# A change to a kernel

A Trainium2 kernel in raw Bass. Each change is traced through the code before it is run; then its result is given, and at the end why.

## The inputs

From the reference program:

~~~python
kernel_name = 'mk_gps_d1_gnn_r8_0c1124'
~~~

The reference program's inputs, by name, type and shape:

~~~text
x: float32 [2500, 512]
src: int32 [80000]
dst: int32 [80000]
L0_gnn_W_e: float32 [8, 512, 64]
L0_gnn_W_r: float32 [8, 512, 64]
L0_gnn_a: float32 [8, 320]
L0_mix_W_in: float32 [512, 512]
L0_mix_b_in: float32 [512]
L0_mix_Wq: float32 [64, 32]
L0_mix_Wk: float32 [64, 32]
L0_mix_Wv: float32 [64, 64]
L0_mix_W_out: float32 [512, 512]
L0_mix_b_out: float32 [512]
L0_ffn_gate_w: float32 [8, 512]
L0_ffn_w1: float32 [8, 256, 512]
L0_ffn_w2: float32 [8, 512, 256]
L0_ffn_w3: float32 [8, 256, 512]
L0_ffn_sw1: float32 [256, 512]
L0_ffn_sw2: float32 [512, 256]
~~~

## The kernel

This version passes the check below. Parts that the changes do not touch are left out, as marked.

~~~python
import concourse.bass as bass
from concourse import mybir
from contextlib import ExitStack
F32 = mybir.dt.float32
BF16 = mybir.dt.bfloat16
I32 = mybir.dt.int32
ALU = mybir.AluOpType
ACT = mybir.ActivationFunctionType
AX = mybir.AxisListType
N, E, F, HEADS, D = 2500, 80000, 512, 8, 64
SLICE, EXPERTS, INNER = 32, 8, 256
P = 128
L = 125
NB = N // L
KF = F // P
GROUP = 2
GE = GROUP * P
CHUNKS = P // HEADS
STRIP = P // KF
MAX_GROUPS = (E + NB * (GE - 1)) // GE
PIECE_GROUPS = -(-MAX_GROUPS // CHUNKS)
GROUPS = PIECE_GROUPS * CHUNKS
ST = GROUPS * GROUP
EP = ST * P
# ... lines 25 to 39 left out
R = D // KF
PARTS = 3
PART_LOADS = 4
EW = F + HEADS
BIG = 1e38
SMALLEST = 1e-15
def linker(eng, sem, base=0):
    count = [0]
    def link(ins):
        count[0] += 1
        ins.then_inc(sem, 1)
        eng.wait_ge(sem, base + count[0])
    link.count = count
    return link
# ... lines 54 to 66 left out
        "row": sb("iota_row", [P, P], F32), "col": sb("iota_col", [P, 1], F32),
        "rowb": sb("iota_row_bf", [P, P], BF16),
        "ident": sb("ident", [P, P], F32), "identb": sb("ident_bf", [P, P], BF16),
# ... lines 70 to 73 left out
def clear_semaphores(nc, sems):
    with nc.Block() as block:
        @block.gpsimd
        def _(pool):
# ... lines 78 to 84 stand in the diff
            return ctx.enter_context(nc.sbuf_tensor(name, shape, dt))
        def ps(name, shape):
            return ctx.enter_context(nc.psum_tensor(name, shape, F32))
        sems = []
        def sem(name):
            sems.append(ctx.enter_context(nc.semaphore(name)))
            return sems[-1]
        taken = [0]
        def of_space(size, dt=F32):
# ... lines 94 to 101 stand in the diff
        WIDE = ROW_SETS * P
        early = of_space(2 * EDGE_COLS + 3 * WIDE + WIDE // 2)
        src_i, dst_i = early[:, 0:EDGE_COLS].bitcast(I32), early[:, EDGE_COLS:2 * EDGE_COLS].bitcast(I32)
# ... lines 105 to 122 left out
        source_of = late[0:V_ROWS, 0:V_SETS * GE].bitcast(I32).rearrange("p (c x) -> p c x", c=V_SETS)
        w_out = late[:, :].rearrange("p (k f) -> p k f", k=KF)
        final = by_row[0]
        w_v = sb("w_v", [P, KF, F])
        qt_all, kt_all = sb("qt_all", [P, 2, N]), sb("kt_all", [P, 2, N])
# ... lines 128 to 134 stand in the diff
        w_node, term = sb("w_node", [P, KF, 2 * HEADS]), sb("term", [P, 3, KF, HEADS])
        stats, moments = sb("stats", [L, NB, 6]), sb("moments", [L, NB, 2])
        deviation, rstd = sb("deviation", [L, NB]), sb("rstd", [L, NB])
        xn, xn_t = [sb(f"xn{h}", [L, F]) for h in range(2)], [sb(f"xn_t{h}", [P, KF, L]) for h in range(2)]
# ... lines 139 to 151 left out
        parity_i, parity = sb("parity_i", [P, 1], I32), sb("parity", [P, 1])
# ... lines 153 to 157 left out
        v_end, v_start, shift, shift_step = sb("v_end", [P, NB]), sb("v_start", [P, NB]), sb("shift", [P, NB]), sb("shift_step", [P, NB])
        v_iota, row_iota = sb("v_iota", [P, V_SETS]), sb("row_iota", [P, ROW_SETS])
# ... lines 160 to 165 stand in the diff
        iotas_ready, consts_ready, ends_set, edges_in, zeroed = (sem(n) for n in ("iotas_ready", "consts_ready", "ends_set", "edges_in", "zeroed"))
        w_in_in, mix_in, w_r_in, w_e_in, a_in, w_out_in = (sem(n) for n in ("w_in_in", "mix_in", "w_r_in", "w_e_in", "a_in", "w_out_in"))
        X_PARTS = 4
        x_in = [sem(f"x_in{i}") for i in range(X_PARTS)]
        v_link, w_in_turned, w_in_kept, folded, fold_kept = (sem(n) for n in ("sort_v_link", "w_in_turned", "w_in_kept", "folded", "fold_kept"))
        product_set, term_set, weights_set, var_set, dev_set = (sem(n) for n in ("product_set", "term_set", "weights_set", "var_set", "dev_set"))
# ... lines 172 to 182 left out
        kxn_set, kxn_turned, kxn_kept, kv_done, kv_set, kvw_done, kvw_kept = (sem(n) for n in ("kxn_set", "kxn_turned", "kxn_kept", "kv_done", "kv_set", "kvw_done", "kvw_kept"))
        mix_done, mix_added = sem("mix_done"), sem("mix_added")
# ... lines 185 to 191 stand in the diff
            return ROW_SETS - 1 if m + ROW_BITS + 1 in (15, 16) else ROW_SETS
        def last_merge(m):
# ... lines 194 to 197 left out
        def _(sp):
            sp.dma_start(src_i, a["src"].rearrange("(p t) -> p t", t=EDGE_COLS)).then_inc(edges_in, 16)
            sp.dma_start(dst_i, a["dst"].rearrange("(p t) -> p t", t=EDGE_COLS)).then_inc(edges_in, 16)
            x_rows = a["x"].rearrange("(t p) f -> p t f", p=L)
# ... lines 202 to 207 stand in the diff
            for t in range(NB):
                sp.wait_ge(he_kept, t + 1)
                sp.dma_start(tab_e[cols(t), :], row_e[0:L, t % 2, :]).then_inc(rows_out[t % 2], 16)
                sp.wait_ge(u_set, t + 1)
                sp.dma_start(tab_v[cols(t), :], row_v[t % 2][0:L, :]).then_inc(rows_out[t % 2], 16)
                sp.wait_ge(part2_set, t + 1)
                sp.dma_start(tab_parts[cols(t), :], row_parts[t % 2].rearrange("p s c -> p (s c)")).then_inc(rows_out[t % 2], 16)
            sp.wait_ge(map_done, 1)
            sp.dma_start(merged[1:1 + EP, :].rearrange("(c v x) o -> v c (x o)", c=V_SETS, v=V_ROWS), merged_i[:, :, :]).then_inc(merged_out, 16)
            sp.dma_start(local_ids.rearrange("(c v) x -> v c x", c=V_SETS), local_b[:, :, :]).then_inc(merged_out, 16)
# ... lines 218 to 223 left out
            for i in range(PART_LOADS):
                sp.dma_start(parts[:, i * per:(i + 1) * per, :, :].rearrange("p b s c -> p b (s c)"),
                             tab_parts[i * per * L:(i + 1) * per * L, :].rearrange("(b p) c -> p b c", p=L)).then_inc(parts_in, 16)
            sp.wait_ge(parts_in, 16 * PART_LOADS)
        @block.gpsimd
        def _(pool):
            g_ = nc.gpsimd
            g_.memset(wqk2[:, :], 0.0)
            g_.memset(wv2[:, :], 0.0).then_inc(zeroed, 1)
            g_.iota(row[:, :], pattern=[[1, P]], base=0, channel_multiplier=0, allow_small_or_imprecise_dtypes=True).then_inc(iotas_ready, 1)
            g_.iota(col[:, :], pattern=[[1, 1]], base=0, channel_multiplier=1, allow_small_or_imprecise_dtypes=True).then_inc(iotas_ready, 1)
            g_.memset(ones[:, :], 1.0).then_inc(consts_ready, 1)
            g_.memset(eps[:, :], 1e-5)
            g_.iota(parity_i[:, :], pattern=[[1, 1]], base=0, channel_multiplier=1).then_inc(iotas_ready, 1)
            g_.iota(row_iota[:, :], pattern=[[P, ROW_SETS]], base=0, channel_multiplier=1, allow_small_or_imprecise_dtypes=True).then_inc(iotas_ready, 1)
            g_.iota(v_iota[:, :], pattern=[[V_ROWS, V_SETS]], base=0, channel_multiplier=1, allow_small_or_imprecise_dtypes=True).then_inc(iotas_ready, 1)
# ... lines 240 to 255 stand in the diff
            def in_place_order(one):
                return one.rearrange("p (h c r) -> p h c r", h=HEADS, c=KF)
            def square(t):
# ... lines 259 to 262 left out
                g_.tensor_tensor(in_place_order(squares[0:L, t % 2, :]), h_r, h_r, ALU.mult).then_inc(square_link, 1)
                pool.wait_ge(square_link, t + 2)
                flat = squares[0:L, t % 2, :].rearrange("p (h d) -> p h d", h=HEADS)
                g_.tensor_tensor(flat, flat, half_prd[0:L, :, :], ALU.mult).then_inc(squares_set, 1)
            def subtract(t, part):
                if part == 0:
# ... lines 269 to 271 left out
                    g_.tensor_tensor(rest[0:L, t % 2, :], row_v[t % 2][0:L, 0:F], row_parts[t % 2][:, 0, 0:F], ALU.subtract).then_inc(rest1_set, 1)
                else:
                    pool.wait_ge(part1_set, t + 1)
                    g_.tensor_tensor(rest[0:L, t % 2, :], rest[0:L, t % 2, :], row_parts[t % 2][:, 1, 0:F], ALU.subtract).then_inc(rest2_set, 1)
            for t in range(NB):
                square(t)
                subtract(t, 0)
                if t >= 1:
                    subtract(t - 1, 1)
            subtract(NB - 1, 1)
        @block.vector
        def _(dve):
            link = linker(dve, v_link)
            v = nc.vector
# ... lines 286 to 292 stand in the diff
            v.memset(rows[0][:, EDGE_COLS:WIDE], float(PAD_RECORD))
            v.memset(zeros[:, :], 0.0)
            v.memset(tail_count[:, 0:1], 0.0)
            v.tensor_copy(rowb[:, :], row[:, :])
            v.tensor_scalar(identb[:, :], row[:, :], col[:, 0:1], None, ALU.is_equal)
            v.tensor_scalar(tri[:, :], row[:, :], col[:, 0:1], None, ALU.is_gt)
            v.tensor_scalar(limit[:, :], row[:, 1:NB + 1], float(L * KEY), None, ALU.mult)
            v.tensor_scalar(first_head[:, :], row[0:1, :], float(SLICE), None, ALU.is_lt)
# ... lines 301 to 324 left out
            dve.sem_inc(rows_sorted, 1)
            def merge_lanes(m):
# ... lines 327 to 346 left out
                dve.sem_inc(lanes_sorted, 1)
            def merge_rows(m):
# ... lines 349 to 356 left out
                if not last_merge(m):
                    dve.sem_inc(rows_sorted, 1)
                else:
                    assert place[0] == 0
            def count_below():
# ... lines 362 to 365 left out
                v.tensor_reduce(below_sum[:, :, :], below[:, :, :, :], AX.X, ALU.add).then_inc(below_set, 1)
# ... lines 367 to 388 left out
            def picks():
# ... lines 390 to 397 left out
                dve.sem_inc(pick_set, 1)
            def split_keys():
                dve.wait_ge(keys_picked, 1)
                v.tensor_copy(group_block[:, :], block_row[0:1, :])
                v.tensor_copy(merged_i[:, 0:2, :], ps_mirror[0:V_ROWS, 0:2 * GE].rearrange("p (c x) -> p c x", c=2))
                v.tensor_copy(merged_i[:, 2, :], ps_plain[0:V_ROWS, 1024 - GE:1024])
                link(v.tensor_copy(key_i, ps_plain[:, 0:ST]))
                link(v.tensor_scalar(source_of[:, :, :], merged_i[:, :, :], KEY.bit_length() - 1, None, ALU.logical_shift_right))
                v.scalar_tensor_tensor(local_b[:, :, :], block_of[0:V_ROWS, :].unsqueeze(2).broadcast_to([V_ROWS, V_SETS, GE]), -float(L), source_of[:, :, :], ALU.mult, ALU.add)
                link(v.tensor_scalar(source_i, key_i, KEY.bit_length() - 1, None, ALU.logical_shift_right))
                v.tensor_scalar(edge["dst"][:, :], key_i, KEY - 1, None, ALU.bitwise_and)
                link(v.tensor_copy(source, source_i))
# ... lines 410 to 416 stand in the diff
                v.tensor_reduce(k_tops[:, :, t], kt_all[:, :, cols(t)], AX.X, ALU.max)
                link(v.tensor_reduce(q_max[:, :], q, AX.X, ALU.max))
                v.tensor_tensor(q_exp[:, :, :], q, q_max[:, :].unsqueeze(2).broadcast_to([L, HEADS, SLICE]), ALU.subtract).then_inc(q_shifted, 1)
            def node_terms(t):
                one_v, parts_u = row_v[t % 2], row_parts[t % 2]
                dve.wait_ge(squares_set, t + 1)
                link(v.tensor_reduce(square_sum[:, :], squares[0:L, t % 2, :].rearrange("p (h d) -> p h d", h=HEADS), AX.X, ALU.add))
                dve.sem_inc(squares_used, 1)
# ... lines 425 to 432 left out
            def soften_q(t):
# ... lines 434 to 438 left out
                v.tensor_tensor(q_soft[t % 2][:, :].rearrange("p (h s) -> p h s", h=HEADS), q_exp[:, :, :],
                                q_inv[:, :].unsqueeze(2).broadcast_to([L, HEADS, SLICE]), ALU.mult).then_inc(q_set, 1)
# ... lines 441 to 444 left out
            def half_merge(n):
                if n % 2 == 0:
# ... lines 447 to 468 stand in the diff
            for t in range(NB):
                if t + 1 < NB:
# ... lines 471 to 494 left out
            dve.wait_ge(kexp_set, X_PARTS)
            link(v.tensor_reduce(k_sum[:, :], kt_all[:, :, :], AX.X, ALU.add))
            link(v.reciprocal(k_inv[:, :], k_sum[:, :]))
            dve.wait_ge(kxn_added, NB)
            for g, acc in enumerate((ps_hr, ps_he)):
# ... lines 500 to 502 left out
            for g in range(2):
# ... lines 504 to 509 stand in the diff
        @block.tensor
        def _(pe):
            t_ = nc.tensor
            pe.wait_ge(consts_ready, 2)
            pe.wait_ge(w_in_in, 16)
            banks = (ps_xt, ps_qk, ps_hr, ps_he)
# ... lines 516 to 585 left out
            def turn_x(t):
# ... lines 587 to 589 left out
                for k in range(KF):
                    ins = t_.transpose(ps_xt[:, k * L:(k + 1) * L], xn[t % 2][:, k * P:(k + 1) * P], ident[0:L, 0:L])
                ins.then_inc(xt_done, 1)
            def turn_q(t):
                pe.wait_ge(q_set, t + 1)
                for g in range(2):
                    ins = t_.transpose(ps_sq[:, 256 + g * L:256 + (g + 1) * L], q_soft[t % 2][:, g * P:(g + 1) * P], ident[0:L, 0:L])
                ins.then_inc(qt_done, 1)
            for n in range(AHEAD):
# ... lines 599 to 612 stand in the diff
                    turn_q(t - 2)
# ... lines 614 to 620 stand in the diff
                elif t == MAP:
                    total_below()
# ... lines 623 to 626 left out
                if t == 0:
                    pe.wait_ge(weights_set, 1)
# ... lines 629 to 698 left out
                    ins = t_.matmul((ps_xt, ps_qk, ps_sq)[t % 3][0:L, :], qt_all[:, g, cols(t)], kvw[:, g, :], start=g == 0, stop=g == 1)
                ins.then_inc(mix_done, 1)
# ... lines 701 to 707 stand in the diff
                act.dma_start(wqk2[h * D:(h + 1) * D, (2 + h) * SLICE:(3 + h) * SLICE], a["L0_mix_Wk"]).then_inc(mix_in, 16)
                act.dma_start(wv2[h * D:(h + 1) * D, h * D:(h + 1) * D], a["L0_mix_Wv"]).then_inc(mix_in, 16)
# ... lines 710 to 717 stand in the diff
                act.wait_ge(w_in_turned, c + 1)
                sc.copy(w_in_t[:, c, :], banks[c][:, :]).then_inc(w_in_kept, 1)
# ... lines 720 to 748 left out
            def keep_x(t):
# ... lines 750 to 752 left out
                sc.copy(xn_t[t % 2][:, :, :], ps_xt[:, 0:KF * L].rearrange("p (k n) -> p k n", k=KF)).then_inc(xt_kept, 1)
# ... lines 754 to 759 left out
            def part(t, n):
                landed, kept = ((hr_kept, part0_set), (rest1_set, part1_set), (rest2_set, part2_set))[n]
                act.wait_ge(landed, t + 1)
# ... lines 763 to 771 left out
            sc.activation(deviation[:, :], moments[:, :, 1], ACT.Sqrt, bias=eps[0:L, 0:1]).then_inc(dev_set, 1)
            keep_x(0)
            for t in range(NB):
# ... lines 775 to 778 left out
                sc.copy(row_v[t % 2][0:L, 0:F].rearrange("p (c h r) -> p h c r", c=KF, h=HEADS),
                        ps_hr[0:L, :].rearrange("p (h c r) -> p h c r", h=HEADS, c=KF)).then_inc(hr_kept, 1)
# ... lines 781 to 789 left out
                sc.copy(row_e[0:L, t % 2, :], ps_he[0:L, :]).then_inc(he_kept, 1)
# ... lines 791 to 832 left out
            act.wait_ge(rows_out[1], 48 * (NB // 2))
            sc.copy(kvw[:, 0, :], ps_hr[:, :])
# ... lines 835 to 845 stand in the diff
    HALF = EW // 2
    with ExitStack() as ctx:
        def sb(name, shape, dt=F32):
            return ctx.enter_context(nc.sbuf_tensor(name, shape, dt))
        def ps(name, shape, dt=F32):
            return ctx.enter_context(nc.psum_tensor(name, shape, dt))
        def sem(name):
            return ctx.enter_context(nc.semaphore(name))
# ... lines 854 to 856 left out
        ids = [sb(f"edge_ids{s}", [L, ID_GROUPS * GE], BF16) for s in range(ID_SETS)]
        onehot_t = [sb(f"source_onehot_t{m}", [L, 2, GROUP, P], BF16) for m in range(MARKS)]
        w, w_abs = rows, [sb(f"w_abs{m}", [P, KF, 2, GE]) for m in range(PAIRS)]
# ... lines 860 to 869 stand in the diff
        located = sem("located")
        ids_in = [sem(f"ids_in{s}") for s in range(ID_SETS)]
        expanded, turned, abs_set = sem("expanded"), sem("w_turned"), sem("abs_set")
        z_set, summed = sem("z_set"), sem("summed")
        differed = sem("differed")
        score_kept = sem("score_kept")
# ... lines 876 to 882 stand in the diff
            return sum(KF + (HEADS if ends_set(m) else 0) for m in range(n % BUFS, n, BUFS))
# ... lines 884 to 893 stand in the diff
                sp.dma_start(keys[rows_of_head, 0:1], merged[0:EP, :].rearrange("(c x) o -> c (x o)", c=CHUNKS)[:, 0:1],
                             allow_slow_non_contiguous=True).then_inc(keys_in, 16)
                sp.dma_start(keys[rows_of_head, PIECE + 1:PIECE + 2], merged[2:2 + EP, :].rearrange("(c x) o -> c (x o)", c=CHUNKS)[:, PIECE - 1:PIECE],
                             allow_slow_non_contiguous=True).then_inc(keys_in, 16)
            for n in range(GROUPS):
                sp.wait_ge(score_kept, n + 1)
                for c in range(KF):
                    sp.dma_start(scores[c * HEADS:(c + 1) * HEADS, n * GE:(n + 1) * GE],
                                 score[n % BUFS][c * STRIP:c * STRIP + HEADS, 0:GE]).then_inc(score_out[n % BUFS], 16)
                if ends_set(n):
                    for h in range(HEADS):
                        sp.dma_start(scores[KF * HEADS + h, (n + 1 - SET) * GE:(n + 1) * GE].rearrange("(t e) -> t e", e=P),
                                     score[n % BUFS][h * SET * GROUP:(h + 1) * SET * GROUP, GE:GE + P]).then_inc(score_out[n % BUFS], 16)
            for h in range(BUFS):
# ... lines 908 to 914 stand in the diff
                    pool.wait_ge(collected, n - RING + 1)
                for j in range(GROUP):
                    tile = n * GROUP + j
                    nc.gpsimd.indirect_dma_start(rows[q][:, j, :], None, tab_v,
                                                 bass.IndirectOffsetOnAxis(ap=edge["dst"][:, tile:tile + 1], axis=0)).then_inc(gathered[q], 16)
# ... lines 920 to 943 stand in the diff
                    at_least(dve, expanded, (n - 2 * MARKS + 2) * GROUP)
                    x = q % ID_GROUPS * GE
                    v.tensor_scalar(onehot_t[n // 2 % MARKS][:, :, :, :].rearrange("p i j e -> p (i j e)"), ids[q // ID_GROUPS][:, x:x + 2 * GE], col[0:L, 0:1], None, ALU.is_equal).then_inc(located, 1)
            def differ(n, q, turn, j):
# ... lines 948 to 950 left out
                v.tensor_tensor(w[q % RING][:, j, :].rearrange("p (a b) -> p a b", a=2), rows[q % RING][:, j, :].rearrange("p (a b) -> p a b", a=2),
                                ps_u[j][:, :, 0:HALF], ALU.subtract).then_inc(differed, 1)
# ... lines 953 to 956 left out
            def multiply(n, q, turn):
                h = n // 2 % PAIRS
                at_least(dve, abs_set, n // 2 * 2 + 2)
                for c in range(n % 2 * KF // 2, (n % 2 + 1) * KF // 2):
                    both = w_abs[h][:, c, :, :].rearrange("p i e -> p (i e)")
                    ins = v.scalar_tensor_tensor(both, both, corner[:, c:c + 1], both, ALU.subtract, ALU.mult)
                ins.then_inc(z_set, 1)
# ... lines 964 to 970 stand in the diff
                at_least(pe, located, n // 2 + 1)
                at_least(pe, differed, n * GROUP + j - 1)
                for half in range(2):
                    for part in range(PARTS):
                        rows_of_part = parts[:, DS(b, 1), part, half * HALF:(half + 1) * HALF].rearrange("p o c -> p (o c)")
                        ins = nc.tensor.matmul(ps_u[j][:, half, 0:HALF], onehot_t[n // 2 % MARKS][:, n % 2, j, :], rows_of_part, start=part == 0, stop=part == PARTS - 1)
# ... lines 977 to 982 left out
            def transpose(n, q, turn):
                at_least(pe, differed, n * GROUP + GROUP)
                at_least(pe, abs_set, n)
                for c in range(KF):
                    for j in range(GROUP):
                        ins = nc.tensor.transpose(ps_w[:, c, j * P:(j + 1) * P], w[q % RING][:, j, c * P:(c + 1) * P], ident[:, :])
                ins.then_inc(turned, 1)
            def add_heads(n, q, turn):
# ... lines 991 to 996 stand in the diff
                if ends_set(n):
                    at_least(pe, collected, n + 1)
                    ins = nc.tensor.transpose(ps_heads[q % 2][:, GE:GE + P], terms[n // SET % 2][:, :, :].rearrange("p h t -> p (h t)"), ident[:, :])
                ins.then_inc(summed, 1)
            in_turns(TURNS, ((2, expand_first), (2, expand_second), (7, add_heads), (3, transpose)), TURN)
        @block.scalar
        def _(act):
            sc = nc.scalar
            def fetch_ids(n, q, turn):
                if q % ID_GROUPS == 0:
                    at_least(act, located, (n - TURN + ID_GROUPS) // 2)
                    act.dma_start(ids[q // ID_GROUPS][:, :], local_ids[DS(n, ID_GROUPS), :].rearrange("g x -> (g x)").partition_broadcast(L)).then_inc(ids_in[q // ID_GROUPS], 16)
# ... lines 1009 to 1017 left out
            def keep_scores(n, q, turn):
# ... lines 1019 to 1021 left out
                sc.copy(score[n % BUFS][:, 0:width], ps_heads[q % 2][:, 0:width]).then_inc(score_kept, 1)
            in_turns(TURNS, ((9, magnitudes), (9, collect), (0, fetch_ids), (13, keep_scores)), TURN)
def softmax_weights(nc, const, scores, keys, keys_in, carry, weights, from_left, sums, denominators):
    with ExitStack() as ctx:
        def sb(name, shape, dt=F32):
            return ctx.enter_context(nc.sbuf_tensor(name, shape, dt))
        def sem(name):
            return ctx.enter_context(nc.semaphore(name))
# ... lines 1030 to 1045 left out
        link_s, ends_set, ends_out, pieces_in = sem("softmax_link"), sem("ends_set"), sem("ends_out"), sem("pieces_in")
# ... lines 1047 to 1051 left out
        def _(sp):
            for k, part in enumerate(score_parts):
                sp.dma_start(part, scores[k * HEADS:(k + 1) * HEADS, :].rearrange("h (c x) -> (h c) x", c=CHUNKS)).then_inc(scores_in[k], 16)
            sp.wait_ge(first_added, 1)
            sp.dma_start(score_parts[1], scores[KF * HEADS:(KF + 1) * HEADS, :].rearrange("h (c x) -> (h c) x", c=CHUNKS)).then_inc(scores_in[KF], 16)
# ... lines 1057 to 1065 left out
        def _(dve):
            v = nc.vector
            link = linker(dve, link_s)
            dve.wait_ge(keys_in, 16 * 3 * HEADS)
# ... lines 1070 to 1078 left out
            for k in range(1, KF):
# ... lines 1080 to 1082 left out
                if k == 1:
                    dve.sem_inc(first_added, 1)
# ... lines 1085 to 1091 left out
            dve.sem_inc(ends_set, 1)
# ... lines 1093 to 1101 left out
            for begin, end in stretches:
# ... lines 1103 to 1105 left out
                v.tensor_tensor(alpha[:, at], alpha[:, at], from_right[:, at], ALU.subtract).then_inc(shifted, 1)
# ... lines 1107 to 1125 left out
                    ins = nc.tensor.transpose(ps_t[b % 2][:, x, :], alpha[:, (i + x) * P:(i + x + 1) * P], const["ident"][:, :])
                ins.then_inc(turned[b % 2], 1)
def gather_messages(nc, const, edge, group_block, weights, tab_e, sums, denominators):
    row = const["row"]
# ... lines 1130 to 1132 left out
    with ExitStack() as ctx:
        def sb(name, shape, dt=F32):
            return ctx.enter_context(nc.sbuf_tensor(name, shape, dt))
        def sem(name):
            return ctx.enter_context(nc.semaphore(name))
# ... lines 1138 to 1149 left out
        link_s = sem("gather_link")
# ... lines 1151 to 1153 left out
        def _(pool):
            for n in range(GROUPS):
# ... lines 1156 to 1158 left out
                for j in range(GROUP):
                    tile = n * GROUP + j
                    nc.gpsimd.indirect_dma_start(rows[q][:, j, :], None, tab_e,
                                                 bass.IndirectOffsetOnAxis(ap=edge["dst"][:, tile:tile + 1], axis=0)).then_inc(gathered[q], 16)
        @block.vector
        def _(dve):
# ... lines 1165 to 1170 left out
            def weigh(n, q, turn):
# ... lines 1172 to 1178 left out
                v.tensor_tensor(messages[h][:, :, :].rearrange("p j (h d) -> p (j h) d", d=D),
                                rows[q % RING][:, :, :].rearrange("p j (h d) -> p (j h) d", d=D),
                                of_group.unsqueeze(2).broadcast_to([P, PAIR, D]), ALU.mult).then_inc(messages_set, 1)
# ... lines 1182 to 1211 left out
def route_and_share(nc, a, const, ffn, x_sb, sums, denominators, spare, raw_space, idle, tokens, tab_x, tab_r, residual_out):
    ident, tri, ones, row, eps = (const[k] for k in ("ident", "tri", "ones", "row", "eps"))
# ... lines 1214 to 1217 left out
    HG = EXPERTS + INNER
# ... lines 1219 to 1227 left out
    with ExitStack() as ctx:
        def sb(name, shape, dt=F32):
            return ctx.enter_context(nc.sbuf_tensor(name, shape, dt))
        def ps(name, shape):
            return ctx.enter_context(nc.psum_tensor(name, shape, F32))
        def sem(name):
            return ctx.enter_context(nc.semaphore(name))
# ... lines 1235 to 1246 left out
        stats, moments = sb("stats2", [L, NB, 6]), sb("moments2", [L, NB, 2])
        deviation, rstd = sb("deviation2", [L, NB]), sb("rstd2", [L, NB])
# ... lines 1249 to 1298 left out
        def _(pool):
            nc.gpsimd.iota(ids[:, :], pattern=[[L, NB]], base=1, channel_multiplier=1)
            nc.gpsimd.iota(tile_iota[:, :], pattern=[[1, TOKEN_TILES]], base=0, channel_multiplier=0, allow_small_or_imprecise_dtypes=True).then_inc(s["iotas"], 1)
# ... lines 1302 to 1305 left out
            for t in range(NB):
                pool.wait_ge(s["y_added"], t + 1)
                nc.gpsimd.dma_start(tab_r[t * L:(t + 1) * L, :], x_sb[:, t, :]).then_inc(residual_out, 16)
# ... lines 1309 to 1311 left out
        def _(dve):
# ... lines 1313 to 1323 left out
            def add_up(c):
                at = slice(c * CHUNK, (c + 1) * CHUNK)
                link(v.tensor_tensor(x_sb[:, at, :], x_sb[:, at, :], sums[:, at, :], ALU.add))
                dve.sem_inc(s["sums_used"], 1)
# ... lines 1328 to 1333 left out
            def normalize(c):
# ... lines 1335 to 1338 left out
                for t in tiles(c):
# ... lines 1340 to 1342 left out
                    v.tensor_scalar(staged[t % STAGED], x_sb[:, t, :], moments[:, t, 0:1], rstd[:, t:t + 1], ALU.subtract, ALU.mult).then_inc(s["staged_set"], 1)
# ... lines 1344 to 1356 left out
            iota = row[0:L, 0:EXPERTS].unsqueeze(1).broadcast_to(shape)
# ... lines 1358 to 1371 left out
            v.tensor_tensor(ahead[:, :, :], running[:, :, :], routed[:, :, :], ALU.subtract).then_inc(s["prefix_set"], 1)
# ... lines 1373 to 1399 left out
            def list_tokens():
# ... lines 1401 to 1403 left out
                dve.sem_inc(s["listed_set"], 1)
# ... lines 1405 to 1408 left out
            for t in range(NB):
                dve.wait_ge(s["y_done"], t + 1)
                v.tensor_tensor(x_sb[:, t, :], ps_y[t % 2][0:L, :], x_sb[:, t, :], ALU.add).then_inc(s["y_added"], 1)
# ... lines 1412 to 1491 left out
        def _(act):
# ... lines 1493 to 1511 left out
            def deviate(c):
                act.wait_ge(s["var"], c + 1)
                at = slice(c * CHUNK, (c + 1) * CHUNK)
                sc.activation(deviation[:, at], moments[:, at, 1], ACT.Sqrt, bias=eps[0:L, 0:1]).then_inc(s["dev"], 1)
# ... lines 1516 to 1525 left out
            def gelu(t):
                act.wait_ge(s["hg_kept"], t + 1)
                one = hid(t)[:, EXPERTS:HG]
                sc.activation(one, one, ACT.Gelu).then_inc(s["gelu_set"], 1)
# ... lines 1530 to 1562 left out
def run_experts(nc, const, ffn, tokens, tab_x, tab_r, residual_out, out):
    ident = const["ident"]
    LAST = TOKEN_TILES - 1
    with ExitStack() as ctx:
        def sb(name, shape, dt=F32):
            return ctx.enter_context(nc.sbuf_tensor(name, shape, dt))
        def ps(name):
            return ctx.enter_context(nc.psum_tensor(name, [P, F], F32))
        def sem(name):
            return ctx.enter_context(nc.semaphore(name))
# ... lines 1573 to 1596 left out
        def _(dve):
            v = nc.vector
            for n in ("turned", "h_turned", "hidden_set", "y_set"):
                dve.sem_inc(s[n], 1)
# ... lines 1601 to 1664 left out
        def _(act):
            sc = nc.scalar
            for n in ("kept", "h_kept", "up_done", "y_done"):
                act.sem_inc(s[n], 1)
# ... lines 1669 to 1690 left out
def program(nc, a, out):
    def dram(name, shape, dt=F32):
        return nc.dram_tensor(name, shape, dt, kind="Internal").ap()
    merged = dram("sorted_records", [EP + 2, 1], I32)
    local_ids = dram("local_ids", [GROUPS, GE], BF16)
    tab_v, tab_e = dram("target_rows", [N, EW]), dram("message_rows", [N, F])
    tab_parts = dram("source_parts", [N, PARTS * EW], BF16)
    tab_x, tab_r = dram("token_rows_in", [N, F]), dram("residual_rows", [N, F])
    scores, carry = dram("scores", [(KF + 1) * HEADS, EP]), dram("carry", [2 * P, 4])
    with ExitStack() as ctx:
        def sb(name, shape, dt=F32):
            return ctx.enter_context(nc.sbuf_tensor(name, shape, dt))
        def sem(name):
            return ctx.enter_context(nc.semaphore(name))
        const = make_constants(nc, sb)
        edge = {"dst": sb("edge_dst", [P, ST], I32), "local": sb("edge_local", [P, ST])}
        group_block = sb("group_block", [1, GROUPS], I32)
        x_sb = sb("x_sb", [L, NB, F])
        assert NB * PARTS * EW <= 2 * (NB * F + CHUNKS * PT * HEADS)
# ... lines 1710 to 1725 stand in the diff
        tokens = {"expert": sb("token_expert", [1, TOKEN_TILES], I32), "id": sb("token_id", [P, TOKEN_TILES], I32),
                  "place": sb("token_place", [P, TOKEN_TILES], I32)}
        residual_out = sem("residual_out")
        route_and_share(nc, a, const, ffn, x_sb, sums, denominators, sums_space[:, EXPERTS * INNER // P * F:NB * F], weights_space, idle, tokens, tab_x, tab_r, residual_out)
        run_experts(nc, const, ffn, tokens, tab_x, tab_r, residual_out, out)
_INS = ['x', 'src', 'dst', 'L0_gnn_W_e', 'L0_gnn_W_r', 'L0_gnn_a', 'L0_mix_W_in', 'L0_mix_b_in', 'L0_mix_Wq',
# ... lines 1732 to 1748 left out
~~~

## The check

Each version is built for the chip and then run in the instruction-level simulator with its race detector on. The run must end, and the outputs must be finite and agree with the reference within bounds. A version can fail by a data race, a semaphore race, a deadlock, NaN or inf, wrong values, a read of memory that it has not written, or a refusal by the build. The simulator fills memory that was never written with NaN and refuses most reads of bytes that still belong to an earlier tile.

## Change 1, to the kernel above

~~~diff
--- before.py
+++ after.py
@@ -78,7 +78,7 @@
             first, last = sems[0].num, sems[-1].num
             assert [one.num for one in sems] == list(range(first, last + 1))
             pool.sem_clear(range(first, last + 1))
-def sort_and_project(nc, a, const, edge, group_block, merged, x_sb, space, tab_v, tab_e, tab_parts, parts, parts_in, local_ids):
+def sort_and_project(nc, a, const, edge, vectors, group_block, merged, x_sb, space, tab_v, tab_e, tab_parts, parts, parts_in, local_ids):
     ident, ones, eps, row, rowb, identb, tri, col = (const[k] for k in ("ident", "ones", "eps", "row", "rowb", "identb", "tri", "col"))
     with ExitStack() as ctx:
         def sb(name, shape, dt=F32):
@@ -94,8 +94,8 @@
             taken[0] += size
             part = space[:, taken[0] - size:taken[0]]
             return part if dt == F32 else part.bitcast(dt)
-        w_e = of_space(KF * F).rearrange("p (k h d) -> p k h d", k=KF, h=HEADS)
-        w_r = of_space(KF * F).rearrange("p (k h d) -> p k h d", k=KF, h=HEADS)
+        w_e = of_space(KF * F).rearrange("p (h k d) -> p h k d", k=KF, h=HEADS)
+        w_r = of_space(KF * F).rearrange("p (h k d) -> p h k d", k=KF, h=HEADS)
         w_qk = of_space(KF * F).rearrange("p (k f) -> p k f", k=KF)
         a_row = of_space(HEADS * 5 * D).rearrange("p (h i d) -> p h i d", h=HEADS, d=D)
         half_prd = of_space(HEADS * D).rearrange("p (h d) -> p h d", h=HEADS)
@@ -128,7 +128,7 @@
         flat_q, flat_k = (one[:, :, :].rearrange("p g n -> p (g n)") for one in (qt_all, kt_all))
         w_in_t = flat_q[:, 0:KF * F].rearrange("p (c f) -> p c f", c=KF)
         w_in = flat_k[:, 0:KF * F].rearrange("p (k f) -> p k f", k=KF)
-        product = [one[:, KF * F:2 * KF * F].rearrange("p (k h d) -> p k h d", k=KF, h=HEADS) for one in (flat_q, flat_k)]
+        product = [one[:, KF * F:2 * KF * F].rearrange("p (h k d) -> p h k d", k=KF, h=HEADS) for one in (flat_q, flat_k)]
         wqk2, wv2 = sb("wqk2", [P, 4 * SLICE]), sb("wv2", [P, 2 * D])
         b_in_col, b_out_row = sb("b_in_col", [P, KF]), sb("b_out_row", [1, F])
         bq_row, bk_col, bv_col = sb("bq_row", [1, HEADS * SLICE]), sb("bk_col", [P, 2]), sb("bv_col", [P, KF])
@@ -160,6 +160,10 @@
         passed, moved = sb("passed", [P, V_SETS, NB - 1]), sb("moved", [P, V_SETS, NB - 1])
         block_of, group_of, beyond = sb("block_of", [P, V_SETS]), sb("group_of", [P, V_SETS]), sb("beyond", [P, V_SETS])
         ends = sb("list_ends", [1, 2], I32)
+        a_abs, prd, minus_prd, tiny = (sb(n, [P, KF]) for n in ("a_abs", "prd", "minus_prd", "tiny"))
+        head_i, head_f, head_sum = sb("head_i", [P, 1], I32), sb("head_f", [P, 1]), sb("head_sum", [P, STRIP])
+        corner, head_weight = vectors["corner"], vectors["head_weight"]
+        vectors_in = sem("vectors_in")
         ps_plain, ps_mirror = ps("ps_plain", [P, 1024]), ps("ps_mirror", [P, 512])
         ps_hr, ps_he, ps_xt, ps_qk, ps_sq = (ps(f"ps_{n}", [P, F]) for n in ("hr", "he", "xt", "qk", "sq"))
         ps_back = ps_plain
@@ -185,7 +189,7 @@
         block_ctx = ExitStack()
         block = block_ctx.enter_context(nc.Block())
         MERGES = SORT_BITS - ROW_BITS
-        AHEAD = 4
+        AHEAD = 3
         TILES_A_PART = NB // X_PARTS
         MAP = 2 * MERGES - AHEAD
         def sets_of(m):
@@ -202,6 +206,10 @@
             for i in range(X_PARTS):
                 at = slice(i * TILES_A_PART, (i + 1) * TILES_A_PART)
                 sp.dma_start(x_sb[:, at, :], x_rows[:, at, :]).then_inc(x_in[i], 16)
+            for tile, part in ((a_abs, 3), (prd, 4)):
+                for h in range(HEADS):
+                    sp.dma_start(tile[h * R:(h + 1) * R, :], a["L0_gnn_a"][h, part * D:(part + 1) * D].rearrange("(c r) -> r c", r=R),
+                                 allow_slow_non_contiguous=True).then_inc(vectors_in, 16)
             sp.wait_ge(ends_set, 1)
             sp.dma_start(merged[0:1, :], ends[:, 0:1]).then_inc(merged_out, 16)
             sp.dma_start(merged[EP + 1:EP + 2, :], ends[:, 1:2]).then_inc(merged_out, 16)
@@ -240,16 +248,17 @@
             g_.iota(head_row_i[:, :], pattern=[[1, 1]], base=0, channel_multiplier=1).then_inc(iotas_ready, 1)
             g_.iota(head_col[:, :, :], pattern=[[-2, 2], [1, P // SLICE], [0, SLICE]], base=0, channel_multiplier=0,
                     allow_small_or_imprecise_dtypes=True).then_inc(iotas_ready, 1)
+            g_.iota(head_i[:, :], pattern=[[1, 1]], base=0, channel_multiplier=1).then_inc(iotas_ready, 1)
             g_.memset(ends[:, :], PAD_RECORD).then_inc(ends_set, 1)
             def a_part(i):
-                return a_row[:, :, i, :].unsqueeze(1).broadcast_to([P, KF, HEADS, D])
+                return a_row[:, :, i, :].unsqueeze(2).broadcast_to([P, HEADS, KF, D])
             pool.wait_ge(a_in, 16)
             g_.tensor_scalar(half_prd, a_row[:, :, 4, :], 0.5, None, ALU.mult).then_inc(square_link, 1)
             pool.wait_ge(fold_kept, 2)
-            pool.wait_ge(w_e_in, 16 * KF)
+            pool.wait_ge(w_e_in, 16)
             g_.tensor_tensor(product[0], w_e, a_part(0), ALU.mult).then_inc(product_set, 1)
             g_.tensor_tensor(product[1], w_e, a_part(1), ALU.mult).then_inc(product_set, 1)
-            pool.wait_ge(w_r_in, 16 * KF)
+            pool.wait_ge(w_r_in, 16)
             pool.wait_ge(term_set, 1)
             g_.tensor_tensor(product[0], w_r, a_part(2), ALU.mult).then_inc(product_set, 1)
             pool.wait_ge(square_link, 1)
@@ -286,7 +295,7 @@
             def order(low, high, low_out, high_out):
                 v.tensor_tensor(low_out, low, high, ALU.min)
                 return v.tensor_tensor(high_out, low, high, ALU.max)
-            dve.wait_ge(iotas_ready, 7)
+            dve.wait_ge(iotas_ready, 8)
             link(v.tensor_scalar(ident[:, :], row[:, :], col[:, 0:1], None, ALU.is_equal))
             dve.sem_inc(consts_ready, 1)
             rows = [late[:, h * WIDE:(h + 1) * WIDE] for h in range(2)]
@@ -410,7 +419,7 @@
                 v.scalar_tensor_tensor(edge["local"][:, :].rearrange("p (v j) -> p v j", j=GROUP), block_row[:, :].unsqueeze(2).broadcast_to([P, GROUPS, GROUP]),
                                        -float(L), source.rearrange("p (v j) -> p v j", j=GROUP), ALU.mult, ALU.add).then_inc(map_done, 1)
             def normalize(t, done):
-                v.tensor_scalar(xn[t % 2][:, :], x_sb[:, t, :], moments[:, t, 0:1], rstd[:, t:t + 1], ALU.subtract, ALU.mult).then_inc(done, 1)
+                v.tensor_scalar(xn[t % 2][:, :].rearrange("n (k p) -> n k p", k=KF), x_sb[:, t, :].rearrange("n (p k) -> n k p", k=KF), moments[:, t, 0:1], rstd[:, t:t + 1], ALU.subtract, ALU.mult).then_inc(done, 1)
             def shift_q(t):
                 q = q_raw[t % 2][:, :].rearrange("p (h s) -> p h s", h=HEADS)
                 dve.wait_ge(qk_kept, t + 1)
@@ -447,22 +456,30 @@
                     merge_lanes(n // 2)
                 else:
                     merge_rows(n // 2)
-            for n in range(AHEAD):
-                half_merge(n)
-            for i, one in ((0, 0), (1, 1), (2, 0)):
-                dve.wait_ge(product_set, i + 1)
-                link(v.tensor_reduce(term[:, i, :, :], product[one], AX.X, ALU.add))
-                dve.sem_inc(term_set, 1)
-            v.tensor_sub(w_node[:, :, 0:HEADS], term[:, 0, :, :], term[:, 2, :, :])
-            v.tensor_add(w_node[:, :, HEADS:2 * HEADS], term[:, 1, :, :], term[:, 2, :, :]).then_inc(weights_set, 1)
-            for i in range(X_PARTS):
+            def moments_of(i):
                 dve.wait_ge(x_in[i], 16)
                 for t in range(i * TILES_A_PART, (i + 1) * TILES_A_PART):
                     ins = v.bn_stats(stats[:, t, :], x_sb[:, t, :])
-            link(ins)
+                return ins
+            def sum_terms(i, one):
+                dve.wait_ge(product_set, i + 1)
+                link(v.tensor_reduce(term[:, i, :, :].rearrange("p k h -> p h k"), product[one], AX.X, ALU.add))
+                dve.sem_inc(term_set, 1)
+            moments_of(0)
+            half_merge(0)
+            sum_terms(0, 0)
+            sum_terms(1, 1)
+            half_merge(1)
+            moments_of(1)
+            half_merge(2)
+            moments_of(2)
+            link(moments_of(3))
             for t in range(NB):
                 ins = v.bn_aggr(moments[:, t, :], stats[:, t, :])
             ins.then_inc(var_set, 1)
+            sum_terms(2, 0)
+            v.tensor_sub(w_node[:, :, 0:HEADS], term[:, 0, :, :], term[:, 2, :, :])
+            v.tensor_add(w_node[:, :, HEADS:2 * HEADS], term[:, 1, :, :], term[:, 2, :, :]).then_inc(weights_set, 1)
             dve.wait_ge(dev_set, 1)
             link(v.reciprocal(rstd[:, :], deviation[:, :]))
             normalize(0, xn_set)
@@ -504,6 +521,20 @@
                 for c in range(2):
                     ins = v.scalar_tensor_tensor(kv_t[:, g, c, :], ps_mirror[:, (2 * g + c) * P:(2 * g + c + 1) * P], bv_col[:, 2 * g + c:2 * g + c + 1], same_head[:, c, :], ALU.add, ALU.mult)
             ins.then_inc(kv_set, 1)
+            link(v.tensor_scalar(head_i[:, :], head_i[:, :], R.bit_length() - 1, None, ALU.logical_shift_right))
+            link(v.tensor_copy(head_f[:, :], head_i[:, :]))
+            v.tensor_scalar(head_sum[:, :], row[:, 0:STRIP], head_f[:, 0:1], None, ALU.is_equal)
+            dve.wait_ge(vectors_in, 16 * 2 * HEADS)
+            link(v.scalar_tensor_tensor(corner[:, :], prd[:, :], -1.0, prd[:, :], ALU.mult, ALU.max))
+            link(v.tensor_scalar(tiny[:, :], corner[:, :], SMALLEST, None, ALU.is_lt))
+            link(v.tensor_scalar(corner[:, :], corner[:, :], SMALLEST, None, ALU.is_ge))
+            link(v.tensor_tensor(prd[:, :], prd[:, :], corner[:, :], ALU.mult))
+            link(v.scalar_tensor_tensor(prd[:, :], tiny[:, :], SMALLEST, prd[:, :], ALU.mult, ALU.add))
+            link(v.reciprocal(corner[:, :], prd[:, :]))
+            link(v.scalar_tensor_tensor(corner[:, :], corner[:, :], 2.0, a_abs[:, :], ALU.mult, ALU.mult))
+            link(v.tensor_scalar(minus_prd[:, :], prd[:, :], -0.5, None, ALU.mult))
+            for c in range(KF):
+                ins = v.tensor_scalar(head_weight[:, c, :], head_sum[:, :], minus_prd[:, c:c + 1], None, ALU.mult)
             for t in range(NB):
                 dve.wait_ge(mix_done, t + 1)
                 v.tensor_tensor(x_sb[:, t, :], (ps_xt, ps_qk, ps_sq)[t % 3][0:L, :], x_sb[:, t, :], ALU.add).then_inc(mix_added, 1)
@@ -599,14 +630,14 @@
                 half_turn(n)
             pe.wait_ge(fold_kept, 2)
             turn_x(0)
-            pe.wait_ge(w_r_in, 16 * KF)
-            pe.wait_ge(w_e_in, 16 * KF)
+            pe.wait_ge(w_r_in, 16)
+            pe.wait_ge(w_e_in, 16)
             for t in range(NB):
                 pe.wait_ge(xt_kept, t + 1)
                 if t >= 1:
                     pe.wait_ge(hr_kept, t)
                 for k in range(KF):
-                    ins = t_.matmul(ps_hr[0:L, :], xn_t[t % 2][:, k, :], w_r[:, k, :, :].rearrange("p h d -> p (h d)"), start=k == 0, stop=k == KF - 1)
+                    ins = t_.matmul(ps_hr[0:L, :].rearrange("p (h d) -> p h d", h=HEADS), xn_t[t % 2][:, k, :], w_r[:, :, k, :], start=k == 0, stop=k == KF - 1)
                 ins.then_inc(hr_done, 1)
                 if t >= 2:
                     pe.wait_ge(s_kept, t)
@@ -614,7 +645,7 @@
                 if t >= 1:
                     pe.wait_ge(he_kept, t)
                 for k in range(KF):
-                    ins = t_.matmul(ps_he[0:L, :], xn_t[t % 2][:, k, :], w_e[:, k, :, :].rearrange("p h d -> p (h d)"), start=k == 0, stop=k == KF - 1)
+                    ins = t_.matmul(ps_he[0:L, :].rearrange("p (h d) -> p h d", h=HEADS), xn_t[t % 2][:, k, :], w_e[:, :, k, :], start=k == 0, stop=k == KF - 1)
                 ins.then_inc(he_done, 1)
                 if t < MAP:
                     half_turn(AHEAD + t)
@@ -701,7 +732,7 @@
         @block.scalar
         def _(act):
             sc = nc.scalar
-            act.dma_start(w_in, a["L0_mix_W_in"].rearrange("(k p) f -> p k f", p=P)).then_inc(w_in_in, 16)
+            act.dma_start(w_in, a["L0_mix_W_in"].rearrange("(p k) f -> p k f", p=P)).then_inc(w_in_in, 16)
             act.wait_ge(zeroed, 1)
             for h in range(2):
                 act.dma_start(wqk2[h * D:(h + 1) * D, h * SLICE:(h + 1) * SLICE], a["L0_mix_Wq"]).then_inc(mix_in, 16)
@@ -710,8 +741,7 @@
             act.dma_start(b_in_col[:, :], a["L0_mix_b_in"].rearrange("(k p) -> p k", p=P), allow_slow_non_contiguous=True).then_inc(mix_in, 16)
             act.dma_start(a_row, a["L0_gnn_a"].rearrange("h (c d) -> h c d", d=D).partition_broadcast(P)).then_inc(a_in, 16)
             for w, name, landed in ((w_e, "L0_gnn_W_e", w_e_in), (w_r, "L0_gnn_W_r", w_r_in)):
-                for k in range(KF):
-                    act.dma_start(w[:, k, :, :], a[name][:, k * P:(k + 1) * P, :].rearrange("h p d -> p h d")).then_inc(landed, 16)
+                act.dma_start(w.rearrange("p h k d -> p h (k d)"), a[name].rearrange("h (p k) d -> p h (k d)", k=KF)).then_inc(landed, 16)
             act.dma_start(b_out_row[:, :], a["L0_mix_b_out"].rearrange("(o f) -> o f", o=1)).then_inc(w_out_in, 16)
             banks = (ps_xt, ps_qk, ps_hr, ps_he)
             for c in range(KF):
@@ -835,11 +865,12 @@
             sc.copy(kvw[:, 1, :], ps_he[:, :]).then_inc(kvw_kept, 1)
         block_ctx.close()
         clear_semaphores(nc, sems)
-def score_edges(nc, a, const, edge, group_block, tab_v, parts, parts_in, scores, merged, keys, keys_in, local_ids):
+def score_edges(nc, a, const, edge, vectors, group_block, tab_v, parts, parts_in, scores, merged, keys, keys_in, local_ids):
     ident, row, col = const["ident"], const["row"], const["col"]
     BUFS, RING, TURN = 3, 6, 12
     ID_GROUPS, ID_SETS = 4, 3
     PAIRS, MARKS, SET = 4, 2, P // (GROUP * HEADS)
+    FILL = 64
     assert GROUPS % SET == 0 and SET % 2 == 0
     TURNS = GROUPS // TURN
     assert TURNS * TURN == GROUPS and GROUP == 2 and ID_GROUPS * ID_SETS == TURN
@@ -860,10 +891,7 @@
         z = w_abs
         terms = [sb(f"edge_terms{m}", [P, HEADS, SET * GROUP]) for m in range(2)]
         score = sbs("score", [P, GE + P])
-        a_abs, prd, minus_prd = sb("a_abs", [P, KF]), sb("prd", [P, KF]), sb("minus_prd", [P, KF])
-        tiny, corner = sb("tiny", [P, KF]), sb("corner", [P, KF])
-        head_i, head_f = sb("head_i", [P, 1], I32), sb("head_f", [P, 1])
-        head_sum, head_weight = sb("head_sum", [P, STRIP]), sb("head_weight", [P, KF, STRIP])
+        corner, head_weight = vectors["corner"], vectors["head_weight"]
         ps_w = ps("ps_w", [P, KF, GE])
         ps_u = [ps(f"ps_u{j}", [P, 2, 512]) for j in range(GROUP)]
         ps_heads = [ps(f"ps_heads{h}", [P, 512]) for h in range(2)]
@@ -876,7 +904,6 @@
         collected = sem("terms_collected")
         gathered = [sem(f"gathered{h}") for h in range(RING)]
         score_out = [sem(f"score_out{h}") for h in range(BUFS)]
-        vectors_in, iota_set, vectors_set, link_s = sem("vectors_in"), sem("head_iota_set"), sem("vectors_set"), sem("score_link")
         def ends_set(n):
             return n % SET == SET - 1
         def stores_before(n):
@@ -884,10 +911,6 @@
         block = ctx.enter_context(nc.Block())
         @block.sync
         def _(sp):
-            for tile, part in ((a_abs, 3), (prd, 4)):
-                for h in range(HEADS):
-                    sp.dma_start(tile[h * R:(h + 1) * R, :], a["L0_gnn_a"][h, part * D:(part + 1) * D].rearrange("(c r) -> r c", r=R),
-                                 allow_slow_non_contiguous=True).then_inc(vectors_in, 16)
             for h in range(HEADS):
                 rows_of_head = slice(h * CHUNKS, (h + 1) * CHUNKS)
                 sp.dma_start(keys[rows_of_head, 1:PIECE + 1], merged[1:1 + EP, :].rearrange("(c x) o -> c (x o)", c=CHUNKS)).then_inc(keys_in, 16)
@@ -908,7 +931,6 @@
                 sp.wait_ge(score_out[h], 16 * stores_before(GROUPS + h))
         @block.gpsimd
         def _(pool):
-            nc.gpsimd.iota(head_i[:, :], pattern=[[1, 1]], base=0, channel_multiplier=1).then_inc(iota_set, 1)
             for n in range(GROUPS):
                 q = n % RING
                 if n >= RING:
@@ -920,24 +942,6 @@
         @block.vector
         def _(dve):
             v = nc.vector
-            link = linker(dve, link_s)
-            dve.wait_ge(iota_set, 1)
-            link(v.tensor_scalar(head_i[:, :], head_i[:, :], R.bit_length() - 1, None, ALU.logical_shift_right))
-            link(v.tensor_copy(head_f[:, :], head_i[:, :]))
-            v.tensor_scalar(head_sum[:, :], row[:, 0:STRIP], head_f[:, 0:1], None, ALU.is_equal)
-            dve.wait_ge(vectors_in, 16 * 2 * HEADS)
-            link(v.scalar_tensor_tensor(corner[:, :], prd[:, :], -1.0, prd[:, :], ALU.mult, ALU.max))
-            link(v.tensor_scalar(tiny[:, :], corner[:, :], SMALLEST, None, ALU.is_lt))
-            link(v.tensor_scalar(corner[:, :], corner[:, :], SMALLEST, None, ALU.is_ge))
-            link(v.tensor_tensor(prd[:, :], prd[:, :], corner[:, :], ALU.mult))
-            link(v.scalar_tensor_tensor(prd[:, :], tiny[:, :], SMALLEST, prd[:, :], ALU.mult, ALU.add))
-            link(v.reciprocal(corner[:, :], prd[:, :]))
-            link(v.scalar_tensor_tensor(corner[:, :], corner[:, :], 2.0, a_abs[:, :], ALU.mult, ALU.mult))
-            link(v.tensor_scalar(minus_prd[:, :], prd[:, :], -0.5, None, ALU.mult))
-            for c in range(KF):
-                ins = v.tensor_scalar(head_weight[:, c, :], head_sum[:, :], minus_prd[:, c:c + 1], None, ALU.mult)
-            link(ins)
-            dve.sem_inc(vectors_set, 1)
             def locate(n, q, turn):
                 if n % 2 == 0:
                     at_least(dve, ids_in[q // ID_GROUPS], turn * 16 + 16)
@@ -964,7 +968,6 @@
             in_turns(TURNS, ((2, differ_first), (2, differ_second), (5, multiply), (0, locate)), TURN)
         @block.tensor
         def _(pe):
-            pe.wait_ge(vectors_set, 1)
             pe.wait_ge(parts_in, 16 * PART_LOADS)
             block_of = {}
             def expand(n, q, j, b):
@@ -991,6 +994,7 @@
                 h = n // 2 % PAIRS
                 at_least(pe, z_set, n // 2 * 2 + 2)
                 at_least(pe, score_kept, n - 1)
+                nc.tensor.matmul(ps_heads[q % 2][:, GE + P:GE + P + FILL], ident[:, :], z[h][:, 0, n % 2, 0:FILL], start=True, stop=True)
                 for c in range(KF):
                     strip = ps_heads[q % 2][c * STRIP:(c + 1) * STRIP, 0:GE]
                     ins = nc.tensor.matmul(strip, head_weight[:, c, :], z[h][:, c, n % 2, :], start=True, stop=True)
@@ -1710,16 +1714,20 @@
         edge_space, denominators = sb("edge_space", [P, NB * F + CHUNKS * PT * HEADS]), sb("denominators", [L, NB, HEADS])
         parts = edge_space[0:L, 0:NB * PARTS * EW // 2].bitcast(BF16).rearrange("p (b s c) -> p b s c", b=NB, s=PARTS)
         parts_in = sem("parts_in")
-        sort_and_project(nc, a, const, edge, group_block, merged, x_sb, edge_space[:, :], tab_v, tab_e, tab_parts, parts, parts_in, local_ids)
+        marks = ExitStack()
+        vectors = {"corner": marks.enter_context(nc.sbuf_tensor("corner", [P, KF], F32)),
+                   "head_weight": marks.enter_context(nc.sbuf_tensor("head_weight", [P, KF, STRIP], F32))}
+        sort_and_project(nc, a, const, edge, vectors, group_block, merged, x_sb, edge_space[:, :], tab_v, tab_e, tab_parts, parts, parts_in, local_ids)
         sums_space = edge_space[:, 0:NB * F]
         weights_space = edge_space[:, NB * F:NB * F + CHUNKS * PT * HEADS]
         weights = weights_space.rearrange("p (c i h) -> p c i h", c=CHUNKS, h=HEADS)
         sums = sums_space[0:L, :].rearrange("p (b f) -> p b f", b=NB)
         keys_in = sem("keys_in")
         with nc.sbuf_tensor("keys", [P, PIECE + 2], I32) as keys:
-            score_edges(nc, a, const, edge, group_block, tab_v, parts, parts_in, scores, merged, keys, keys_in, local_ids)
+            score_edges(nc, a, const, edge, vectors, group_block, tab_v, parts, parts_in, scores, merged, keys, keys_in, local_ids)
             softmax_weights(nc, const, scores, keys, keys_in, carry, weights, sums_space[:, 0:PIECE], sums, denominators)
         gather_messages(nc, const, edge, group_block, weights, tab_e, sums, denominators)
+        marks.close()
         ffn = {"up": sb("up_t", [P, KF, EXPERTS, 2 * INNER]), "down": sums_space[:, 0:EXPERTS * INNER // P * F].rearrange("p (e i f) -> p e i f", e=EXPERTS, f=F),
                "gate_up": sb("gate_up_t", [P, KF, EXPERTS + INNER]), "shared_down": sb("shared_down_t", [P, INNER // P, F])}
         idle = [edge["local"][:, :], edge["dst"][:, :].bitcast(F32)]
~~~

### Trace

1. The hunks in order:
   - `w_e`, `w_r` and `product` go from (k h d) to (h k d), same sizes.
   - New tiles `a_abs`, `prd`, `minus_prd`, `tiny`, `head_i`, `head_f`, `head_sum`; semaphore `vectors_in`; `corner` and `head_weight` arrive in `vectors`.
   - `AHEAD` goes 4 to 3.
   - SP gets 16 small loads.
   - Pool gets one iota, a new `a_part` axis, and waits of 16.
   - DVE waits for 8 iotas, permutes `xn`, reorders its prologue and computes the vectors near its end.
   - PE gets waits of 16 and 3-D matmul operands.
   - ACT loads `w_in` as (p k) and each weight in one DMA.
   - `score_edges` loses its vector setup and gains a `FILL` matmul.
   - `program` opens and closes `marks`.

2. Does the feature permutation agree everywhere? `normalize` writes xn[n, k*128+p] = x[n, 4p+k]. `turn_x` transposes columns k*128..k*128+127, so partition p of `xn_t[:, k, :]` holds feature 4p+k. At k=0, p=0 that is feature 0; at k=3, p=127 it is 511. The load `"h (p k) d -> p h (k d)"` puts W[h, 4p+k, d] in `w[p, h, k, d]`, and `w_in[p, k, f]` is W_in[4p+k, f]. All contract the same feature at the same (p, k). Products folded from `w_in` inherit its row order. The fold and `kxn` bodies are left out; any block k of columns there has the same meaning. `bn_stats` reads unpermuted `x_sb`, and the residual add uses `x_sb`, so the output order is untouched.

3. Are the new operands legal? The rhs `w_r[:, :, k, :]` is [128, 8, 64] with head step 256 and the output view is [125, 8, 64], contiguous, 512 fp32 values: one 2 KiB bank, which the Trainium skill's PSUM page sets as the limit of one matmul. The DMA's source merges (k d): k steps 64 and d steps 1, 256 contiguous elements. `normalize` reads with step 4 and writes step 1. On Pool, `a_part` is [P, 8, 4, 64] with a zero step on axis 2, matching `product`. All hold.

4. Is `term` still [p, k, h]? The reduction of [p, h, k, d] over d gives [p, h, k], and the output is viewed `"p k h -> p h k"`. `w_node[:, :, 0:HEADS]` then reads [p, k, h]. Correct.

5. Weight waits: one DMA each increments `w_e_in` and `w_r_in` by 16, so 16 is the full count. Pool and PE printed waits all ask 16. No printed line still asks 64.

6. `iotas_ready`: row, col, parity_i, row_iota, v_iota, head_row_i, head_col are 7; head_i makes 8. DVE waits for 8, so `head_i` is written long before its shift.

7. Could the new DVE prologue deadlock? After `half_merge(0)` DVE waits for product_set 1. Pool gets there after fold_kept 2 and w_e_in 16. PE's printed loop of `half_turn(n)` is followed at once by its fold_kept wait, and the folds are in the left-out lines; with the printed order they precede the loop, needing `consts_ready`, `w_in_in` and ACT, not a later DVE step. `sum_terms(0, 0)` raises term_set to 1, releasing Pool's third product; `sum_terms(2, 0)` waits for 3. `half_turn(1)` and `half_turn(2)` wait on sorting by DVE, which does not wait on anything PE does after them. PE then waits in `turn_x(0)` for xn, which follows `half_merge(2)`, moments, `var_set` and `dev_set`. ACT's sqrt needs only `var_set` at its printed line. No cycle shows.

8. Could `qt_all` or `kt_all` overwrite a product not yet reduced, now that `sum_terms(2, 0)` comes after `var_set`? Those tiles need q and k of block 0, which need `xn`, and `normalize(0, xn_set)` follows the linked third reduction on DVE. The link waits for its completion. Likewise product[0] is rewritten only after term_set 1, following the linked reduction. Closed.

9. Does moving `bn_stats` break `bn_aggr`? All 20 blocks are written by the four `moments_of` calls; x_in[i] is waited in each. The linked last `bn_stats` stands before the first `bn_aggr`, and the DVE queue is strict FIFO by the Trainium skill's TensorE page. Closed.

10. `AHEAD` = 3: PE's prologue does n = 0, 1, 2, then `half_turn(AHEAD + t)` for t < MAP = 2*MERGES-3. The first is n=3 at t=0, and the last is n = 2*MERGES-1; none is lost or repeated. MERGES is 10, so MAP goes 16 to 17, and `total_below()` at t=17 leaves blocks 18 and 19 for the steps after it. DVE's matching lines in the loop are left out; `half_merge` is a function of n. The parity split by n%2 is independent of `AHEAD`. Nothing printed fixes a 4.

11. The vectors in the sort block: a_abs and prd loads are 2*8 DMAs, each covering 16 partitions, all 128 in total; the wait is 256, the full count. `head_i >> 4` gives heads 0 to 7. `head_sum` is unlinked, but eight linked later DVE instructions finish before `head_weight` reads it. `corner` and `minus_prd` are linked before use. The last `head_weight` writes have no link; NB further DVE `mix_added` instructions follow in FIFO order, then the Block ends, then another Block clears semaphores, before PE of `score_edges` reads it. The removed `vectors_set` wait is thus covered by the Block ends.

12. `clear_semaphores` asserts contiguous numbers: `vectors_in` comes through `sem()`, which appends to `sems`, in allocation order. Its count is complete before the clear because DVE waited for 256. Closed.

13. Names and lifetime: `a_abs`, `prd` and the others now exist only in the sort; `corner` and `head_weight` are allocated once in `program`. `marks` opens after `edge_space`, all inner contexts close before `marks.close()`, and `ffn` is allocated after it. Its last reader is `score_edges`. Growth is under 1 KiB per partition.

14. `FILL`: columns 384 to 447 of a 512-column bank, lhsT `ident`, rhs z[h][:, 0, n%2, 0:64], after z_set is reached. Does its start clear a sum in progress? Each strip matmul has start and stop both True, so nothing accumulates. Does ACT still read that bank? `keep_scores` of n-2 is waited by `at_least(pe, score_kept, n - 1)`, just above. ACT's printed copy takes 0:width; its width line is left out, and even GE+P = 384 stops short. The z read ends before `summed`, on the last matmul: PE completes matmuls in program order. Closed.

15. Nothing certain was found. The riskiest access is PE's read of `head_weight` with `vectors_set` gone, closed by `block_ctx.close()` and the clearing Block. Next is the late third product, closed by DVE order before `normalize(0, xn_set)`. The left-out loop lines around `AHEAD` hold the remaining doubt. The forecast is a pass.

Verdict before the run: it passes the check (chance of passing: 84 in 100).

### Result

The version passed the check. It also gave the right result on a Trainium2 chip.

## Why change 1 passed

A near version failed with a data race:

~~~text
PsumBankConflict: PSUM bank conflict (core 0): Activation READ(ps_heads0) and the earlier PE WRITE(ps_heads0) both use PSUM bank 6, partitions 0-31, and nothing orders them: the earlier instruction is PE instruction #9434 and engine Activation is only synchronized with PE instructions through #9433.
Prior Instruction I-37752 :  PE Matmult out=[dt.float32@ps_heads0_set+384:[[512, 128], [1, 64]]] in=[dt.float32@w_abs2_set:[[2048, 128], [1, 64]], dt.float32@ident_set:[[128, 128], [1, 128]]] start_tensor_calc=True stop_tensor_calc=True tile_size=(128, 128) tile_position=(0, 0) 
[cut]
~~~

From that version to this one:

~~~diff
--- before.py
+++ after.py
@@ -995,8 +995,8 @@
                 at_least(pe, z_set, n // 2 * 2 + 2)
                 at_least(pe, score_kept, n - 1)
+                nc.tensor.matmul(ps_heads[q % 2][:, GE + P:GE + P + FILL], ident[:, :], z[h][:, 0, n % 2, 0:FILL], start=True, stop=True)
                 for c in range(KF):
                     strip = ps_heads[q % 2][c * STRIP:(c + 1) * STRIP, 0:GE]
                     ins = nc.tensor.matmul(strip, head_weight[:, c, :], z[h][:, c, n % 2, :], start=True, stop=True)
-                nc.tensor.matmul(ps_heads[q % 2][:, GE + P:GE + P + FILL], ident[:, :], z[h][:, 0, n % 2, 0:FILL], start=True, stop=True)
                 if ends_set(n):
                     at_least(pe, collected, n + 1)
~~~

The change could most easily have broken at the added `FILL` matmul in `add_heads`. It writes columns 384 to 447 of `ps_heads[q % 2]`, and ACT's `keep_scores` copies that same bank.

The only increment in `add_heads` is `ins.then_inc(summed, 1)`. `ins` is the last strip matmul, or the transpose when `ends_set(n)`. The `FILL` matmul is not assigned to `ins`, but it is issued before the strips. The skill's TensorE page says matmuls start and complete in program order, so `summed` also covers it. On the other side, `at_least(pe, score_kept, n - 1)` stands just above it and covers the copy of group n-2, the bank's previous user.

In the near version the same line stood after the strip loop. In a group without the transpose, `summed` then fired on the last strip with `FILL` still to come. The message fits: ACT is synchronized through #9433, while #9434 writes `ps_heads0_set+384`, 64 columns, from `w_abs2` and `ident`. Disjoint columns do not help: the message names the bank and partitions 0-31, and the skill's PSUM page says the collision goes by bank and quadrant. The near version on a chip: not run.

The trace in hindsight. The forecast was right. Step 14 came nearest: it closed the earlier copy by `score_kept` and noted that `summed` sits on the last matmul and that PE completes in order. It applied that order only to the `z` read, not to `FILL`'s write against ACT's copy of the same group. It leaned on "stops short", a column argument that does not protect within a bank. Step 15 ranked `head_weight` as riskiest instead. Steps 7 and 10 rested partly on left-out fold and loop lines; the simulator pass settles those doubts for the simulated run, and the correct chip result agrees.

To carry over. When a matmul is added to a PSUM bank that another engine reads, check whether it is issued before the instruction that carries the semaphore increment; unused columns of the bank give no protection.
